# A change to a kernel

A Trainium2 kernel in raw Bass. Each change is traced through the code before it is run; then its result is given, and at the end why.

## The inputs

The reference program's inputs, by name, type and shape:

~~~text
x: float32 [1, 64, 256, 256]
L0_conv_pair: float32 [1, 256, 256, 128]
L0_conv_Wq: float32 [256, 256]
L0_conv_bq: float32 [256]
L0_conv_Wk: float32 [256, 256]
L0_conv_bk: float32 [256]
L0_conv_Wv: float32 [256, 256]
L0_conv_bv: float32 [256]
L0_conv_Wpb: float32 [128, 8]
L0_conv_bpb: float32 [8]
L0_conv_Wo: float32 [256, 256]
L0_conv_bo: float32 [256]
L0_conv_gamma: float32 [256]
L0_conv_beta: float32 [256]
L1_conv_z: float32 [1, 256, 33]
L1_conv_Xw1: float32 [33, 64]
L1_conv_Xb1: float32 [64]
L1_conv_Xw2: float32 [64, 64]
L1_conv_Xb2: float32 [64]
L1_conv_Xw3: float32 [64, 64]
L1_conv_Xb3: float32 [64]
L1_conv_Xwo: float32 [64, 64]
L1_conv_Xfreq: float32 [1, 64]
L1_conv_Yw1: float32 [33, 64]
L1_conv_Yb1: float32 [64]
L1_conv_Yw2: float32 [64, 64]
L1_conv_Yb2: float32 [64]
L1_conv_Yw3: float32 [64, 64]
L1_conv_Yb3: float32 [64]
L1_conv_Ywo: float32 [64, 64]
L1_conv_Yfreq: float32 [1, 64]
L1_conv_bias: float32 [64]
L2_conv_z: float32 [1, 256, 33]
L2_conv_Xw1: float32 [33, 64]
L2_conv_Xb1: float32 [64]
L2_conv_Xw2: float32 [64, 64]
L2_conv_Xb2: float32 [64]
L2_conv_Xw3: float32 [64, 64]
L2_conv_Xb3: float32 [64]
L2_conv_Xwo: float32 [64, 64]
L2_conv_Xfreq: float32 [1, 64]
L2_conv_Yw1: float32 [33, 64]
L2_conv_Yb1: float32 [64]
L2_conv_Yw2: float32 [64, 64]
L2_conv_Yb2: float32 [64]
L2_conv_Yw3: float32 [64, 64]
L2_conv_Yb3: float32 [64]
L2_conv_Ywo: float32 [64, 64]
L2_conv_Yfreq: float32 [1, 64]
L2_conv_bias: float32 [64]
L3_conv_z: float32 [1, 256, 33]
L3_conv_Xw1: float32 [33, 64]
L3_conv_Xb1: float32 [64]
L3_conv_Xw2: float32 [64, 64]
L3_conv_Xb2: float32 [64]
L3_conv_Xw3: float32 [64, 64]
L3_conv_Xb3: float32 [64]
L3_conv_Xwo: float32 [64, 64]
L3_conv_Xfreq: float32 [1, 64]
L3_conv_Yw1: float32 [33, 64]
L3_conv_Yb1: float32 [64]
L3_conv_Yw2: float32 [64, 64]
L3_conv_Yb2: float32 [64]
L3_conv_Yw3: float32 [64, 64]
L3_conv_Yb3: float32 [64]
L3_conv_Ywo: float32 [64, 64]
L3_conv_Yfreq: float32 [1, 64]
L3_conv_bias: float32 [64]
~~~

## The kernel

This version passes the check below.

~~~python
import math
from contextlib import ExitStack
import concourse.bass as bass
from concourse import mybir
import numpy as np
L = 256
D = 256
P = 128
B = L // P
H = 8
HD = D // H
Q = H // 4
C_PAIR = 128
LAYERS = 3
HALF = 64
PAD = L + P
LN_EPS = 1e-5
ROUND = 1.5 * 2.0 ** 23
TWO_PI = (6.28125, 0.0019350051879882812, 3.019916e-07)
PI_BELOW = 3.1415925
PAIR_ROWS = 16
def build(nc, x, xT, pairT, w, wpb, bpb, bcol, brow, zT, w1, w2, fbias, decay, ident, cbias, out):
    fp32 = mybir.dt.float32
    f32r = mybir.dt.float32r
    ALU = mybir.AluOpType
    ACT = mybir.ActivationFunctionType
    N = x.shape[0]
    SCALE = 1.0 / math.sqrt(HD)
    filters_dram = nc.dram_tensor("filters_dram", (LAYERS, P, PAD), fp32, kind="Internal").ap()
    pb_dram = nc.dram_tensor("pb_dram", (H, L, L), fp32, kind="Internal").ap()
    with ExitStack() as ctx:
        def sb(name, shape, dtype=fp32):
            return ctx.enter_context(nc.sbuf_tensor(name, shape, dtype))
        def bank(name):
            return ctx.enter_context(nc.psum_tensor(name, [P, 512], fp32))
        def sem(name):
            return ctx.enter_context(nc.semaphore(name))
        W = sb("W", [P, 4, B, D])
        WS = sb("WS", [P, 4, 2, B, D], f32r)
        wpb_sb = sb("wpb_sb", [P, 32])
        bpb_sb = sb("bpb_sb", [P, 1])
        bcol_sb = sb("bcol_sb", [P, 3, Q])
        bq_scaled = sb("bq_scaled", [P, Q])
        brow_sb = sb("brow_sb", [P, 3, D])
        ident_sb = sb("ident_sb", [P, P])
        cbias_sb = sb("cbias_sb", [P, LAYERS, N])
        minus_half = sb("minus_half", [P, B])
        zT_sb = sb("zT_sb", [P, LAYERS, L])
        w1_sb = sb("w1_sb", [P, LAYERS, HALF])
        w2_sb = sb("w2_sb", [P, 3, LAYERS, HALF])
        fbias_sb = sb("fbias_sb", [P, LAYERS, 4])
        decay_sb = sb("decay_sb", [P, L])
        arg = sb("arg", [P, LAYERS, L])
        turns = sb("turns", [P, LAYERS, L])
        hid = sb("hid", [P, LAYERS, L])
        taps = sb("taps", [P, LAYERS, PAD])
        pair_sb = [sb(f"pair_sb{u}", [P, PAIR_ROWS * L]) for u in range(2)]
        pb_stage = [sb(f"pb_stage{u}", [P, 2, 512]) for u in range(2)]
        PB = sb("PB", [P, H, B, L])
        XT = sb("XT", [P, B, L])
        XR = sb("XR", [P, B, D])
        XTS = sb("XTS", [P, 2, B, L], f32r)
        QK = sb("QK", [P, 2, Q, L])
        QKS = sb("QKS", [P, 4, Q, L], f32r)
        STACK = sb("STACK", [P, 4, 2, Q, L], f32r)
        V = sb("V", [P, B, D])
        PR = sb("PR", [P, H, B, L])
        PT = sb("PT", [P, H, B, L])
        neg_max = sb("neg_max", [P, H, B])
        row_sum = sb("row_sum", [P, H, B])
        inv_sum = sb("inv_sum", [P, H, B])
        AO = sb("AO", [P, 2, Q, L], f32r)
        Y = sb("Y", [P, B, D])
        stats = sb("stats", [P, B, 6])
        mean_var = sb("mean_var", [P, B, 2])
        var_eps = sb("var_eps", [P, B])
        rstd = sb("rstd", [P, B])
        X1 = sb("X1", [P, B, D])
        X = sb("X", [P, B, D])
        U = sb("U", [P, L])
        US = sb("US", [P, 2, L], f32r)
        OUT = sb("OUT", [P, B, D])
        TP = sb("TP", [P, LAYERS, 2, L])
        TYS = sb("TYS", [P, LAYERS, 2, L], f32r)
        S_bank = [bank("S_bank0"), bank("S_bank1")]
        T_bank = [bank("T_bank0"), bank("T_bank1")]
        A_bank = [bank("A_bank0"), bank("A_bank1")]
        C_bank = [bank("C_bank0"), bank("C_bank1")]
        PAIR_BANKS = (T_bank, (A_bank[1], C_bank[1]))
        const_loaded = sem("const_loaded")
        filt_loaded = sem("filt_loaded")
        wpb_loaded = sem("wpb_loaded")
        const_made = sem("const_made")
        ws_ready = sem("ws_ready")
        bq_ready = sem("bq_ready")
        filt_mm = sem("filt_mm")
        filt_step = sem("filt_step")
        filt_sin = sem("filt_sin")
        filt_stored = sem("filt_stored")
        pair_loaded = [sem("pair_loaded0"), sem("pair_loaded1")]
        pb_mm = sem("pb_mm")
        pb_copied = sem("pb_copied")
        pb_stored = [sem("pb_stored0"), sem("pb_stored1")]
        pb_loaded = sem("pb_loaded")
        xt_loaded = sem("xt_loaded")
        xr_loaded = sem("xr_loaded")
        toep_loaded = [sem(f"toep_loaded{l}") for l in range(LAYERS)]
        out_stored = sem("out_stored")
        q_done, q_ready = sem("q_done"), sem("q_ready")
        k_done, k_ready = sem("k_done"), sem("k_ready")
        v_done, v_ready = sem("v_done"), sem("v_ready")
        xts_ready = sem("xts_ready")
        qks_step = sem("qks_step")
        stack_loaded = [sem(f"stack_loaded{c}") for c in range(4)]
        s_done = sem("s_done")
        max_done = sem("max_done")
        exp_done = sem("exp_done")
        inv_done = sem("inv_done")
        norm_done = sem("norm_done")
        t_done = sem("t_done")
        pt_even, pt_odd = sem("pt_even"), sem("pt_odd")
        av_done = sem("av_done")
        ao_high, ao_low = sem("ao_high"), sem("ao_low")
        wo_done = sem("wo_done")
        xr_biased = sem("xr_biased")
        res_done = sem("res_done")
        ln_step = sem("ln_step")
        rstd_ready = sem("rstd_ready")
        x1_ready = sem("x1_ready")
        c_done = sem("c_done")
        u_ready, u_low = sem("u_ready"), sem("u_low")
        tys_step = [sem(f"tys_step{l}") for l in range(LAYERS)]
        x_ready = sem("x_ready")
        dve_idle, pool_idle = sem("dve_idle"), sem("pool_idle")
        def exists(channel):
            return not isinstance(channel, int) or 0 <= channel < N
        def over_channels(eng, step):
            for n in range(3):
                step(n)
            with eng.Fori(3, N - 2) as n:
                step(n)
            for n in range(N - 2, N + 2):
                step(n)
        def wait(eng, s, value):
            if not (isinstance(value, int) and value <= 0):
                eng.wait_ge(s, value)
        def wait_apart(eng, s, value, idle):
            if not (isinstance(value, int) and value <= 0):
                eng.wait_ge(s, value)
                eng.sem_inc(idle, 1)
        def toeplitz_product(psum, lhs, tile, signal):
            for m in range(B):
                cols = slice(m * L, (m + 1) * L)
                nc.tensor.matmul(psum[:, cols], lhs[:, 0, m * P:(m + 1) * P], tile[:, ::-1],
                                 start=True, stop=False)
                last = nc.tensor.matmul(psum[:, m * L + P:(m + 1) * L], lhs[:, 1, m * P:(m + 1) * P],
                                        tile[:, :P - 1:-1], start=False, stop=True)
            last.then_inc(signal, 1)
        def split_toeplitz_product(psum, layer, low_ready, signal):
            def wide(m, up, tp, start=False, stop=False):
                return nc.tensor.matmul(psum[:, m * L:(m + 1) * L], US[:, up, m * P:(m + 1) * P],
                                        TYS[:, layer, tp, ::-1], start=start, stop=stop)
            for m in range(B):
                wide(m, 0, 0, start=True)
                wide(m, 0, 1)
                nc.tensor.matmul(psum[:, m * L + P:(m + 1) * L], U[:, m * P:(m + 1) * P],
                                 TP[:, layer, 1, :P - 1:-1], start=False, stop=False)
                if m == 0:
                    nc.tensor.wait_ge(u_low, low_ready)
                last = wide(m, 1, 0, stop=True)
            last.then_inc(signal, 1)
        PARTS = ((1, 0), (0, 1), (0, 0))
        def project_T(psum, which, signal):
            for m in range(Q):
                for i, (wp, xp) in enumerate(PARTS):
                    for k in range(B):
                        last = nc.tensor.matmul(psum[:, m * L:(m + 1) * L], WS[:, which, wp, k, m * P:(m + 1) * P],
                                                XTS[:, xp, k, :], start=(i + k == 0),
                                                stop=(i + k == len(PARTS) + B - 2))
            last.then_inc(signal, 1)
        def stack(eng, k, c):
            wait(eng, s_done, 8 * (k - 1) + (2 * c + 2))
            eng.wait_ge(qks_step, 4 * k + 4)
            for g, parts in enumerate((slice(0, 3, 2), slice(1, 3, 1), slice(0, 4, 3), slice(1, 4, 2))):
                eng.dma_start(STACK[32 * g:32 * g + 32, c, :, :, :].bitcast(fp32),
                              QKS[32 * c:32 * c + 32, parts, :, :].bitcast(fp32)).then_inc(stack_loaded[c], 16)
        def load_toeplitz(eng, n, layer):
            src = bass.AP(tensor=filters_dram.tensor, offset=filters_dram.offset + n * PAD + layer * P * PAD,
                          ap=[[1, P], [HALF * PAD, 2], [1, L]])
            eng.dma_start(TP[:, layer, :, :], src).then_inc(toep_loaded[layer], 16)
        block = ctx.enter_context(nc.Block())
        @block.sync
        def _(sp):
            def load_pair(u, chunk):
                sp.dma_start(pair_sb[u][:, :], pairT[:, bass.ds(chunk * (PAIR_ROWS * L), PAIR_ROWS * L)])\
                    .then_inc(pair_loaded[u], 16)
            def load_xt(n):
                sp.dma_start(XT[:, :, :], xT[bass.ds(n, 1), :, :].rearrange("a (k p) l -> p (a k) l", p=P))\
                    .then_inc(xt_loaded, 16)
            def load_x(n):
                sp.dma_start(XR[:, :, :], x[bass.ds(n, 1), :, :].rearrange("a (b p) d -> p (a b) d", p=P))\
                    .then_inc(xr_loaded, 16)
            for dst, src in ((zT_sb, zT), (w1_sb, w1), (w2_sb, w2), (fbias_sb, fbias), (decay_sb, decay)):
                sp.dma_start(dst[tuple(slice(None) for _ in src.shape)], src).then_inc(filt_loaded, 16)
            for dst, src in ((wpb_sb, wpb), (bpb_sb, bpb)):
                sp.dma_start(dst[:, :], src).then_inc(wpb_loaded, 16)
            load_pair(0, 0)
            load_pair(1, 1)
            for which in range(4):
                sp.dma_start(W[:, which, :, :], w[which].rearrange("(k p) d -> p k d", p=P)).then_inc(const_loaded, 16)
            for dst, src in ((bcol_sb, bcol), (ident_sb, ident), (cbias_sb, cbias)):
                sp.dma_start(dst[tuple(slice(None) for _ in src.shape)], src).then_inc(const_loaded, 16)
            sp.dma_start(brow_sb[:, :, :], bass.AP(tensor=brow.tensor, offset=brow.offset,
                                                   ap=[[0, P], [D, 3], [1, D]])).then_inc(const_loaded, 16)
            load_xt(0)
            load_x(0)
            def load_pairs(g):
                for u in range(2):
                    sp.wait_ge(pb_mm, 2 * g + (u + 1))
                    load_pair(u, 2 * g + (u + 2))
            def load_pb(b, first, rows, chunks):
                for u in range(2):
                    sp.wait_ge(pb_stored[u], 64 * (chunks // 2))
                src = bass.AP(tensor=pb_dram.tensor, offset=pb_dram.offset + (b * P + first) * L,
                              ap=[[L, rows], [L * L, H], [1, L]])
                sp.dma_start(PB[first:first + rows, :, b, :], src).then_inc(pb_loaded, 16)
            CHUNKS = L // PAIR_ROWS
            half, late = CHUNKS // 4 + 1, CHUNKS // 2 - 1
            with sp.Fori(0, half) as g:
                load_pairs(g)
            load_pb(0, 0, P, CHUNKS // 2)
            with sp.Fori(half, late) as g:
                load_pairs(g)
            sp.wait_ge(xts_ready, 2)
            load_xt(1)
            load_pb(1, 0, P - 2 * PAIR_ROWS, CHUNKS - 2)
            load_pb(1, P - 2 * PAIR_ROWS, 2 * PAIR_ROWS, CHUNKS)
            def step(n):
                def next_toeplitz(layer):
                    if exists(n - 2) and exists(n - 1):
                        sp.wait_ge(c_done, 6 * (n - 2) + (2 * layer + 2))
                        load_toeplitz(sp, n - 1, layer)
                def next_stack(c):
                    if exists(n) and exists(n + 1):
                        stack(sp, n + 1, c)
                next_toeplitz(0)
                next_stack(0)
                next_stack(1)
                if exists(n) and exists(n + 2):
                    sp.wait_ge(xts_ready, 2 * n + 4)
                    load_xt(n + 2)
                next_stack(2)
                next_toeplitz(1)
                if exists(n - 1) and exists(n):
                    sp.wait_ge(res_done, n)
                    load_x(n)
                next_stack(3)
                next_toeplitz(2)
                if exists(n - 2):
                    sp.wait_ge(x_ready, 3 * (n - 2) + 3)
                    sp.dma_start(out[bass.ds(n - 2, 1), :, :].rearrange("a (b p) d -> p (a b) d", p=P),
                                 OUT[:, :, :]).then_inc(out_stored, 16)
            over_channels(sp, step)
            sp.wait_ge(out_stored, 16 * N)
        @block.tensor
        def _(pe):
            def filter_layer(stage):
                if stage:
                    pe.wait_ge(filt_sin, stage)
                for layer in range(LAYERS):
                    dst = S_bank[layer // 2][:, (layer % 2) * L:(layer % 2 + 1) * L]
                    for s in range(2):
                        rows = slice(HALF * s, HALF * (s + 1))
                        lhs = w1_sb[rows, layer, :] if stage == 0 else w2_sb[rows, stage - 1, layer, :]
                        rhs = zT_sb[rows, layer, :] if stage == 0 else hid[rows, layer, :]
                        last = nc.tensor.matmul(dst[rows, :], lhs, rhs, start=True, stop=True)
                last.then_inc(filt_mm, 1)
            def pair_chunk(g, first):
                for u in range(2):
                    pe.wait_ge(pair_loaded[u], 16 * g + 16)
                    if not first:
                        pe.wait_ge(pb_copied, 4 * g + (2 * u - 2))
                    for k in range(2):
                        for c in range(4):
                            run = 4 * k + c
                            last = nc.tensor.matmul(PAIR_BANKS[u][k][32 * c:32 * c + 32, :], wpb_sb[:, :],
                                                    pair_sb[u][:, 512 * run:512 * (run + 1)], start=True, stop=True)
                    last.then_inc(pb_mm, 1)
            pe.wait_ge(filt_loaded, 16 * 5)
            filter_layer(0)
            pe.wait_ge(wpb_loaded, 32)
            for stage in range(1, 4):
                pair_chunk(stage - 1, stage == 1)
                filter_layer(stage)
            pair_chunk(3, False)
            pe.wait_ge(xts_ready, 2)
            pe.wait_ge(ws_ready, 2)
            project_T(C_bank[0], 0, q_done)
            project_T(A_bank[0], 1, k_done)
            with pe.Fori(4, L // PAIR_ROWS // 2) as g:
                pair_chunk(g, False)
            pe.wait_ge(pb_copied, 2 * (L // PAIR_ROWS))
            def scores(n, h):
                if not exists(n):
                    return
                if h % 2 == 0:
                    pe.wait_ge(stack_loaded[h // 2], 64 * n + 64)
                if isinstance(n, int) and n == 0 and h == 0:
                    pe.wait_ge(filt_step, 1 + 3 * 9 + LAYERS)
                wait(pe, max_done, 16 * n + (2 * h - 2))
                for b in range(B):
                    last = nc.tensor.matmul(S_bank[h % 2][:, b * L:(b + 1) * L],
                                            STACK[:, h // 2, 0, h % 2, b * P:(b + 1) * P],
                                            STACK[:, h // 2, 1, h % 2, :], start=True, stop=True)
                last.then_inc(s_done, 1)
            def values(n):
                if not exists(n):
                    return
                pe.wait_ge(k_ready, 2 * n + 2)
                for t in range(B):
                    for i, (wp, xp) in enumerate(PARTS):
                        for k in range(B):
                            last = nc.tensor.matmul(A_bank[0][:, t * D:(t + 1) * D],
                                                    XTS[:, xp, k, t * P:(t + 1) * P], WS[:, 2, wp, k, :],
                                                    start=(i + k == 0), stop=(i + k == len(PARTS) + B - 2))
                last.then_inc(v_done, 1)
            def transposes(n, h):
                if not exists(n):
                    return
                pe.wait_ge(norm_done, 16 * n + (2 * h + 2))
                wait(pe, (pt_even, pt_odd)[h % 2], 4 * n + h // 2)
                for b in range(B):
                    for j in range(B):
                        last = nc.tensor.transpose(T_bank[h % 2][:, j * L + b * P:j * L + (b + 1) * P],
                                                   PR[:, h, b, j * P:(j + 1) * P], ident_sb[:, :])
                last.then_inc(t_done, 1)
            def attend(n, q):
                if not exists(n):
                    return
                pe.wait_ge(pt_even, 4 * n + (2 * q + 2))
                pe.wait_ge(pt_odd, 4 * n + (2 * q + 2))
                if q == 0:
                    pe.wait_ge(v_ready, n + 1)
                    wait(pe, res_done, n)
                else:
                    pe.wait_ge(ao_low, 2 * n + 1)
                for j in range(B):
                    for c in range(4):
                        h = 4 * q + c
                        last = nc.tensor.matmul(A_bank[1][32 * c:32 * c + 32, q * L:(q + 1) * L],
                                                V[:, j, HD * h:HD * (h + 1)], PT[:, h, j, :],
                                                start=(j == 0), stop=(j == B - 1))
                last.then_inc(av_done, 1)
            def project_out(n):
                if not exists(n):
                    return
                pe.wait_ge(ao_low, 2 * n + 2)
                for b in range(B):
                    for i, (wp, ap) in enumerate(PARTS):
                        for k in range(Q):
                            last = nc.tensor.matmul(A_bank[1][:, b * D:(b + 1) * D],
                                                    AO[:, ap, k, b * P:(b + 1) * P], WS[:, 3, wp, k, :],
                                                    start=(i + k == 0), stop=(i + k == len(PARTS) + Q - 2))
                last.then_inc(wo_done, 1)
            def next_q(k):
                if not exists(k):
                    return
                pe.wait_ge(xts_ready, 2 * k + 2)
                wait(pe, u_low, 3 * (k - 3) + 1)
                project_T(C_bank[0], 0, q_done)
            def next_k(k):
                if not exists(k):
                    return
                pe.wait_ge(v_ready, k)
                project_T(A_bank[0], 1, k_done)
            def conv(m, layer, side):
                if not exists(m):
                    return
                if side == 0:
                    pe.wait_ge(toep_loaded[layer], 16 * m + 16)
                    if layer == 0:
                        pe.wait_ge(x1_ready, 2 * m + 2)
                        wait(pe, u_low, 3 * m)
                    else:
                        pe.wait_ge(x_ready, 3 * m + layer)
                    if layer < 2:
                        last_q = 2 * m + 6 + 2 * layer
                        pe.wait_ge(q_ready, min(last_q, 2 * N) if isinstance(m, int) else last_q)
                    toeplitz_product(C_bank[0], X if layer else X1, TP[:, layer, 0, :], c_done)
                else:
                    pe.wait_ge(u_ready, 3 * m + (layer + 1))
                    if layer == 0:
                        wait(pe, x_ready, 3 * m)
                    pe.wait_ge(tys_step[layer], 2 * m + 2)
                    split_toeplitz_product(C_bank[1], layer, 3 * m + (layer + 1), c_done)
            def step(n):
                scores(n, 0)
                values(n)
                transposes(n - 1, 6)
                scores(n, 1)
                transposes(n - 1, 7)
                conv(n - 2, 0, 0)
                scores(n, 2)
                attend(n - 1, 1)
                transposes(n, 0)
                next_q(n + 1)
                scores(n, 3)
                conv(n - 2, 0, 1)
                transposes(n, 1)
                next_k(n + 1)
                scores(n, 4)
                conv(n - 2, 1, 0)
                transposes(n, 2)
                project_out(n - 1)
                scores(n, 5)
                conv(n - 2, 1, 1)
                transposes(n, 3)
                scores(n, 6)
                transposes(n, 4)
                scores(n, 7)
                conv(n - 2, 2, 0)
                attend(n, 0)
                conv(n - 2, 2, 1)
                transposes(n, 5)
            over_channels(pe, step)
        @block.scalar
        def _(act):
            def sine(stage):
                act.wait_ge(filt_step, 1 + 9 * (stage + 1))
                nc.scalar.activation(hid[:, :, :], arg[:, :, :], ACT.Sin).then_inc(filt_sin, 1)
            def pair_chunk(g, first):
                for u in range(2):
                    act.wait_ge(pb_mm, 2 * g + (u + 1))
                    if not first:
                        act.wait_ge(pb_stored[u], 64 * g)
                    for k in range(2):
                        nc.scalar.activation(pb_stage[u][:, k, :], PAIR_BANKS[u][k][:, :], ACT.Identity,
                                             bias=bpb_sb[:, 0:1]).then_inc(pb_copied, 1)
                    act.wait_ge(pb_copied, 4 * g + (2 * u + 2))
                    for c in range(4):
                        dst = bass.AP(tensor=pb_dram.tensor,
                                      offset=pb_dram.offset + (2 * g + u) * (PAIR_ROWS * L) + c * 512,
                                      ap=[[L * L, H], [4 * 512, 2], [1, 512]])
                        act.dma_start(dst, pb_stage[u][32 * c:32 * c + H, :, :]).then_inc(pb_stored[u], 16)
            act.wait_ge(wpb_loaded, 32)
            for stage in range(3):
                sine(stage)
                pair_chunk(stage, stage == 0)
            act.wait_ge(filt_step, 1 + 3 * 9 + LAYERS)
            for layer in range(LAYERS):
                act.dma_start(filters_dram[layer], taps[:, layer, :]).then_inc(filt_stored, 16)
            act.wait_ge(const_loaded, 16 * 8)
            nc.scalar.mul(bq_scaled[:, :], bcol_sb[:, 0, :], SCALE).then_inc(bq_ready, 1)
            pair_chunk(3, False)
            def copy_q(n):
                act.wait_ge(q_done, n + 1)
                wait(act, qks_step, 4 * n - 2)
                for q in range(Q):
                    nc.scalar.activation(QK[:, 0, q, :], C_bank[0][:, q * L:(q + 1) * L], ACT.Identity,
                                         bias=bq_scaled[:, q:q + 1], scale=SCALE).then_inc(q_ready, 1)
            def copy_k(n):
                act.wait_ge(k_done, n + 1)
                wait(act, qks_step, 4 * n)
                for q in range(Q):
                    nc.scalar.activation(QK[:, 1, q, :], A_bank[0][:, q * L:(q + 1) * L], ACT.Identity,
                                         bias=bcol_sb[:, 1, q:q + 1]).then_inc(k_ready, 1)
            act.wait_ge(bq_ready, 1)
            copy_q(0)
            copy_k(0)
            pair_chunk(4, False)
            act.wait_ge(filt_stored, 16 * LAYERS)
            for layer in range(LAYERS):
                load_toeplitz(act, 0, layer)
            for c in range(4):
                stack(act, 0, c)
            with act.Fori(5, L // PAIR_ROWS // 2) as g:
                pair_chunk(g, False)
            def exps(n, h, blocks=range(B)):
                if not exists(n):
                    return
                for b in blocks:
                    act.wait_ge(max_done, 16 * n + (2 * h + b + 1))
                    nc.scalar.activation(PR[:, h, b, :], PR[:, h, b, :], ACT.Exp, bias=neg_max[:, h, b:b + 1],
                                         scale=-1.0, accum_out=row_sum[:, h, b:b + 1]).then_inc(exp_done, 1)
            def copy_v(n):
                if not exists(n):
                    return
                act.wait_ge(v_done, n + 1)
                wait(act, av_done, 2 * n)
                nc.scalar.copy(V[:, :, :], A_bank[0][:, :]).then_inc(v_ready, 1)
            def copy_pt(n, h):
                if not exists(n):
                    return
                act.wait_ge(t_done, 8 * n + (h + 1))
                nc.scalar.copy(PT[:, h, :, :], T_bank[h % 2][:, :]).then_inc((pt_even, pt_odd)[h % 2], 1)
            def copy_ao(n, q):
                if not exists(n):
                    return
                act.wait_ge(av_done, 2 * n + (q + 1))
                nc.scalar.activation(AO[:, 0, q, :], A_bank[1][:, q * L:(q + 1) * L], ACT.Identity,
                                     bias=bcol_sb[:, 2, q:q + 1]).then_inc(ao_high, 1)
            def copy_u(m, layer):
                if not exists(m):
                    return
                act.wait_ge(c_done, 6 * m + (2 * layer + 1))
                nc.scalar.copy(US[:, 0, :], C_bank[0][:, 0:L])
                nc.scalar.copy(U[:, :], C_bank[0][:, L:2 * L]).then_inc(u_ready, 1)
            def step(n):
                exps(n, 0)
                copy_pt(n - 1, 6)
                exps(n, 1)
                copy_u(n - 2, 0)
                exps(n, 2)
                copy_ao(n - 1, 1)
                copy_v(n)
                copy_pt(n, 0)
                if exists(n + 1):
                    copy_q(n + 1)
                exps(n, 3)
                if exists(n + 1):
                    copy_k(n + 1)
                exps(n, 4)
                copy_u(n - 2, 1)
                copy_pt(n, 2)
                exps(n, 5)
                copy_pt(n, 3)
                exps(n, 6, (0,))
                copy_u(n - 2, 2)
                exps(n, 6, (1,))
                copy_pt(n, 4)
                exps(n, 7)
                copy_ao(n, 0)
                copy_pt(n, 5)
            over_channels(act, step)
        @block.vector
        def _(dve):
            steps = [0]
            def chained(ins):
                steps[0] += 1
                ins.then_inc(filt_step, 1)
                dve.wait_ge(filt_step, steps[0])
            chained(nc.vector.memset(taps[:, :, :], 0.0))
            dve.wait_ge(filt_loaded, 16 * 5)
            for stage in range(3):
                dve.wait_ge(filt_mm, stage + 1)
                for layer in range(LAYERS):
                    chained(nc.vector.tensor_scalar(arg[:, layer, :],
                                                    S_bank[layer // 2][:, (layer % 2) * L:(layer % 2 + 1) * L],
                                                    fbias_sb[:, layer, stage:stage + 1], fbias_sb[:, layer, 3:4],
                                                    ALU.add, ALU.mult))
                chained(nc.vector.tensor_scalar(turns[:, :, :], arg[:, :, :], 1.0 / (2.0 * math.pi), ROUND,
                                                ALU.mult, ALU.add))
                chained(nc.vector.tensor_scalar_sub(turns[:, :, :], turns[:, :, :], ROUND))
                for part in TWO_PI:
                    chained(nc.vector.scalar_tensor_tensor(arg[:, :, :], turns[:, :, :], -part, arg[:, :, :],
                                                           ALU.mult, ALU.add))
                chained(nc.vector.tensor_scalar(arg[:, :, :], arg[:, :, :], PI_BELOW, -PI_BELOW, ALU.min, ALU.max))
            dve.wait_ge(filt_mm, 4)
            for layer in range(LAYERS):
                chained(nc.vector.tensor_tensor(taps[:, layer, 0:L],
                                                S_bank[layer // 2][:, (layer % 2) * L:(layer % 2 + 1) * L],
                                                decay_sb[:, :], ALU.mult))
            dve.wait_ge(const_loaded, 16 * 8)
            flat = "p w k d -> p w (k d)"
            nc.vector.tensor_copy(WS[:, :, 0, :, :].rearrange(flat), W[:, :, :, :].rearrange(flat)).then_inc(ws_ready, 1)
            dve.wait_ge(ws_ready, 1)
            nc.vector.tensor_tensor(WS[:, :, 1, :, :].rearrange(flat), W[:, :, :, :].rearrange(flat),
                                    WS[:, :, 0, :, :].bitcast(fp32).rearrange(flat), ALU.subtract).then_inc(ws_ready, 1)
            def split(n, which, ready):
                if not exists(n):
                    return
                dve.wait_ge(ready, 2 * n + 2)
                if which == 0:
                    for c in range(4):
                        wait(dve, stack_loaded[c], 64 * n)
                flat = "p q l -> p (q l)"
                high, low = QKS[:, 2 * which, :, :], QKS[:, 2 * which + 1, :, :]
                nc.vector.tensor_copy(high.rearrange(flat), QK[:, which, :, :].rearrange(flat)).then_inc(qks_step, 1)
                dve.wait_ge(qks_step, 4 * n + (2 * which + 1))
                nc.vector.tensor_tensor(low.rearrange(flat), QK[:, which, :, :].rearrange(flat),
                                        high.bitcast(fp32).rearrange(flat), ALU.subtract).then_inc(qks_step, 1)
            split(0, 0, q_ready)
            split(0, 1, k_ready)
            dve.wait_ge(pb_loaded, 16 * 3)
            def next_image(m, layer):
                dve.wait_ge(c_done, 6 * m + (2 * layer + 2))
                if layer == LAYERS - 1:
                    wait(dve, out_stored, 16 * m)
                dst = OUT if layer == LAYERS - 1 else X
                nc.vector.scalar_tensor_tensor(dst[:, :, :].rearrange("p b d -> p (b d)"),
                                               (X if layer else X1)[:, :, :].rearrange("p b d -> p (b d)"),
                                               cbias_sb[:, layer, bass.ds(m, 1)], C_bank[1][:, :],
                                               ALU.mult, ALU.add).then_inc(x_ready, 1)
            def image(m, layer):
                if exists(m):
                    next_image(m, layer)
            def image_low(m, layer):
                if not exists(m):
                    return
                dve.wait_ge(u_ready, 3 * m + (layer + 1))
                nc.vector.tensor_tensor(US[:, 1, :], C_bank[0][:, 0:L], US[:, 0, :].bitcast(fp32), ALU.subtract)\
                    .then_inc(u_low, 1)
            def maxima(n, h):
                if not exists(n):
                    return
                wait_apart(dve, s_done, 8 * n + (h + 1), dve_idle)
                for b in range(B):
                    nc.vector.tensor_tensor_reduce(out=PR[:, h, b, :], in0=S_bank[h % 2][:, b * L:(b + 1) * L],
                                                   in1=PB[:, h, b, :], scale=-1.0, scalar=3.0e38, op0=ALU.add,
                                                   op1=ALU.min, accum_out=neg_max[:, h, b:b + 1])\
                        .then_inc(max_done, 1)
            def inverse(n, h):
                if not exists(n):
                    return
                dve.wait_ge(exp_done, 16 * n + (2 * h + 2))
                nc.vector.reciprocal(inv_sum[:, h, :], row_sum[:, h, :]).then_inc(inv_done, 1)
            def copy_pt(n, h):
                if not exists(n):
                    return
                dve.wait_ge(t_done, 8 * n + (h + 1))
                nc.vector.tensor_copy(PT[:, h, :, :].rearrange("p j i -> p (j i)"), T_bank[1][:, :])\
                    .then_inc(pt_odd, 1)
            def attention_low(n, q):
                if not exists(n):
                    return
                dve.wait_ge(ao_high, 2 * n + (q + 1))
                nc.vector.scalar_tensor_tensor(AO[:, 1, q, :], A_bank[1][:, q * L:(q + 1) * L],
                                               bcol_sb[:, 2, q:q + 1], AO[:, 0, q, :].bitcast(fp32),
                                               ALU.add, ALU.subtract).then_inc(ao_low, 1)
            def residual(n):
                if not exists(n):
                    return
                dve.wait_ge(wo_done, n + 1)
                dve.wait_ge(xr_biased, n + 1)
                wait(dve, x1_ready, 2 * n)
                nc.vector.tensor_tensor(Y[:, :, :].rearrange("p b d -> p (b d)"), A_bank[1][:, :],
                                        XR[:, :, :].rearrange("p b d -> p (b d)"), ALU.add).then_inc(res_done, 1)
            def statistics(n):
                if not exists(n):
                    return
                dve.wait_ge(res_done, n + 1)
                for b in range(B):
                    nc.vector.bn_stats(stats[:, b, :], Y[:, b, :]).then_inc(ln_step, 1)
            def centre(n):
                if not exists(n):
                    return
                wait_apart(dve, ln_step, 7 * n + 2, dve_idle)
                for b in range(B):
                    nc.vector.bn_aggr(mean_var[:, b, :], stats[:, b, :]).then_inc(ln_step, 1)
                dve.wait_ge(ln_step, 7 * n + 4)
                nc.vector.tensor_scalar_add(var_eps[:, :], mean_var[:, :, 1], LN_EPS).then_inc(ln_step, 1)
                for b in range(B):
                    nc.vector.scalar_tensor_tensor(Y[:, b, :], Y[:, b, :], mean_var[:, b, 0:1], brow_sb[:, 1, :],
                                                   ALU.subtract, ALU.mult).then_inc(ln_step, 1)
            def normalised(n):
                if not exists(n):
                    return
                dve.wait_ge(ln_step, 7 * n + 7)
                dve.wait_ge(rstd_ready, n + 1)
                wait(dve, x_ready, 3 * n - 2)
                for b in range(B):
                    nc.vector.scalar_tensor_tensor(X1[:, b, :], Y[:, b, :], rstd[:, b:b + 1], brow_sb[:, 2, :],
                                                   ALU.mult, ALU.add).then_inc(x1_ready, 1)
            def step(n):
                maxima(n, 0)
                attention_low(n - 1, 0)
                copy_pt(n - 1, 7)
                inverse(n, 0)
                maxima(n, 1)
                maxima(n, 2)
                inverse(n, 1)
                image_low(n - 2, 0)
                inverse(n, 2)
                attention_low(n - 1, 1)
                maxima(n, 3)
                image(n - 2, 0)
                split(n + 1, 0, q_ready)
                inverse(n, 3)
                copy_pt(n, 1)
                maxima(n, 4)
                split(n + 1, 1, k_ready)
                inverse(n, 4)
                image_low(n - 2, 1)
                maxima(n, 5)
                image(n - 2, 1)
                residual(n - 1)
                maxima(n, 6)
                inverse(n, 5)
                statistics(n - 1)
                maxima(n, 7)
                image_low(n - 2, 2)
                inverse(n, 6)
                centre(n - 1)
                inverse(n, 7)
                normalised(n - 1)
                image(n - 2, 2)
            over_channels(dve, step)
        @block.gpsimd
        def _(pool):
            nc.gpsimd.memset(minus_half[:, :], -0.5).then_inc(const_made, 1)
            pool.wait_ge(const_made, 1)
            pool.wait_ge(const_loaded, 16 * 8)
            def split_xt(n):
                wait_apart(pool, xt_loaded, 16 * n + 16, pool_idle)
                wait_apart(pool, v_done, n, pool_idle)
                nc.gpsimd.tensor_scalar(XTS[:, 0, :, :], XT[:, :, :], 1.0, 1.0, ALU.mult, ALU.mult)\
                    .then_inc(xts_ready, 1)
                pool.wait_ge(xts_ready, 2 * n + 1)
                nc.gpsimd.tensor_tensor(XTS[:, 1, :, :], XT[:, :, :], XTS[:, 0, :, :].bitcast(fp32), ALU.subtract)\
                    .then_inc(xts_ready, 1)
            def split_toeplitz(m, layer):
                if not exists(m):
                    return
                wait_apart(pool, toep_loaded[layer], 16 * m + 16, pool_idle)
                wait_apart(pool, c_done, 6 * (m - 1) + (2 * layer + 2), pool_idle)
                nc.gpsimd.tensor_scalar(TYS[:, layer, 0, :], TP[:, layer, 1, :], 1.0, 1.0, ALU.mult, ALU.mult)\
                    .then_inc(tys_step[layer], 1)
                pool.wait_ge(tys_step[layer], 2 * m + 1)
                nc.gpsimd.tensor_tensor(TYS[:, layer, 1, :], TP[:, layer, 1, :],
                                        TYS[:, layer, 0, :].bitcast(fp32), ALU.subtract).then_inc(tys_step[layer], 1)
            split_xt(0)
            split_toeplitz(0, 0)
            def normalise(n, h):
                if not exists(n):
                    return
                wait_apart(pool, inv_done, 8 * n + (h + 1), pool_idle)
                for b in range(B):
                    nc.gpsimd.tensor_scalar(PR[:, h, b, :], PR[:, h, b, :], inv_sum[:, h, b:b + 1], 1.0,
                                            ALU.mult, ALU.mult).then_inc(norm_done, 1)
            def bias_x(n):
                if not exists(n):
                    return
                pool.wait_ge(xr_loaded, 16 * n + 16)
                for b in range(B):
                    last = nc.gpsimd.tensor_tensor(XR[:, b, :], XR[:, b, :], brow_sb[:, 0, :], ALU.add)
                last.then_inc(xr_biased, 1)
            def deviation(n):
                if not exists(n):
                    return
                pool.wait_ge(ln_step, 7 * n + 5)
                nc.gpsimd.tensor_tensor(rstd[:, :], var_eps[:, :], minus_half[:, :], ALU.pow).then_inc(rstd_ready, 1)
            def step(n):
                normalise(n - 1, 7)
                if exists(n + 1):
                    split_xt(n + 1)
                normalise(n, 0)
                split_toeplitz(n - 2, 1)
                normalise(n, 1)
                normalise(n, 2)
                split_toeplitz(n - 2, 2)
                normalise(n, 3)
                if exists(n - 2):
                    split_toeplitz(n - 1, 0)
                bias_x(n - 1)
                normalise(n, 4)
                normalise(n, 5)
                deviation(n - 1)
                normalise(n, 6)
            over_channels(pool, step)
def kernel(**inputs):
    import concourse.bacc as bacc
    from concourse.bass_utils import run_bass_kernel_spmd as run
    a = {k: np.asarray(v) for k, v in inputs.items()}
    f32 = np.float32
    x = a["x"][0]
    n = x.shape[0]
    def on_partitions(blocks, width):
        t = np.zeros((P,) + width, f32)
        for s, per_layer in enumerate(blocks):
            for layer, arr in enumerate(per_layer):
                t[HALF * s:HALF * s + arr.shape[0], layer, :arr.shape[1]] = arr
        return t
    def filt(name):
        return [[a[f"L{layer}_conv_{s}{name}"] for layer in range(1, 4)] for s in "XY"]
    zT = on_partitions([[a[f"L{layer}_conv_z"][0, ::-1].T for layer in range(1, 4)]] * 2, (LAYERS, L))
    w1 = on_partitions(filt("w1"), (LAYERS, HALF))
    w2 = np.stack([on_partitions(filt(k), (LAYERS, HALF)) for k in ("w2", "w3", "wo")], 1)
    fbias = np.zeros((P, LAYERS, 4), f32)
    for k, name in enumerate(("b1", "b2", "b3", "freq")):
        for s, arrs in enumerate(filt(name)):
            for layer, arr in enumerate(arrs):
                fbias[HALF * s:HALF * (s + 1), layer, k] = arr.reshape(-1)
    t = np.linspace(0.0, 1.0, L).astype(f32)
    deltas = np.linspace(math.log(0.01) / 1.5, math.log(0.01) / 0.3, n).astype(f32)
    window = np.exp(-np.abs(deltas)[:, None].astype(np.float64) * t[None, ::-1]).astype(f32)
    decay = np.zeros((P, L), f32)
    decay[0:n] = window / (2 * L)
    decay[HALF:HALF + n] = window
    by_pair = np.arange(D).reshape(4, 2, HD).transpose(1, 0, 2).reshape(D)
    wpb = np.zeros((C_PAIR, 32), f32)
    wpb[:, :H] = a["L0_conv_Wpb"]
    bpb = np.zeros((4, 32), f32)
    bpb[:, :H] = a["L0_conv_bpb"]
    arrays = {
        "x": x,
        "xT": x.transpose(0, 2, 1),
        "pairT": a["L0_conv_pair"][0].transpose(2, 0, 1).reshape(C_PAIR, L * L),
        "w": np.stack([a["L0_conv_Wq"][:, by_pair], a["L0_conv_Wk"][:, by_pair], a["L0_conv_Wv"], a["L0_conv_Wo"]]),
        "wpb": wpb,
        "bpb": bpb.reshape(P, 1),
        "bcol": np.stack([b.reshape(Q, P).T for b in
                          (a["L0_conv_bq"][by_pair], a["L0_conv_bk"][by_pair], a["L0_conv_bv"])], 1),
        "brow": np.stack([a[f"L0_conv_{k}"] for k in ("bo", "gamma", "beta")]),
        "zT": zT, "w1": w1, "w2": w2, "fbias": fbias, "decay": decay,
        "ident": np.eye(P, dtype=f32),
        "cbias": np.broadcast_to(np.stack([a[f"L{layer}_conv_bias"] for layer in range(1, 4)]), (P, LAYERS, n)),
    }
    arrays = {f"in_{k}": np.ascontiguousarray(v) for k, v in arrays.items()}
    nc = bacc.Bacc("TRN2", target_bir_lowering=False, num_devices=1)
    args = [nc.dram_tensor(k, v.shape, mybir.dt.from_np(v.dtype), kind="ExternalInput").ap() for k, v in arrays.items()]
    args.append(nc.dram_tensor("out", (n, L, D), mybir.dt.float32, kind="ExternalOutput").ap())
    build(nc, *args)
    got = run(nc, [arrays], core_ids=[0])
    return got.results[0]["out"].reshape(1, n, L, D)
~~~

## The check

Each version is built for the chip and then run in the instruction-level simulator with its race detector on. The run must end, and the outputs must be finite and agree with the reference within bounds. A version can fail by a data race, a semaphore race, a deadlock, NaN or inf, wrong values, a read of memory that it has not written, or a refusal by the build. The simulator fills memory that was never written with NaN and refuses most reads of bytes that still belong to an earlier tile.

## Change 1, to the kernel above

~~~diff
--- before.py
+++ after.py
@@ -226,13 +226,14 @@
                 sp.dma_start(PB[first:first + rows, :, b, :], src).then_inc(pb_loaded, 16)
             CHUNKS = L // PAIR_ROWS
             half, late = CHUNKS // 4 + 1, CHUNKS // 2 - 1
-            with sp.Fori(0, half) as g:
+            load_pairs(0)
+            sp.wait_ge(xts_ready, 2)
+            load_xt(1)
+            with sp.Fori(1, half) as g:
                 load_pairs(g)
             load_pb(0, 0, P, CHUNKS // 2)
             with sp.Fori(half, late) as g:
                 load_pairs(g)
-            sp.wait_ge(xts_ready, 2)
-            load_xt(1)
             load_pb(1, 0, P - 2 * PAIR_ROWS, CHUNKS - 2)
             load_pb(1, P - 2 * PAIR_ROWS, 2 * PAIR_ROWS, CHUNKS)
             def step(n):
@@ -297,9 +298,6 @@
             pe.wait_ge(ws_ready, 2)
             project_T(C_bank[0], 0, q_done)
             project_T(A_bank[0], 1, k_done)
-            with pe.Fori(4, L // PAIR_ROWS // 2) as g:
-                pair_chunk(g, False)
-            pe.wait_ge(pb_copied, 2 * (L // PAIR_ROWS))
             def scores(n, h):
                 if not exists(n):
                     return
@@ -393,9 +391,16 @@
                         wait(pe, x_ready, 3 * m)
                     pe.wait_ge(tys_step[layer], 2 * m + 2)
                     split_toeplitz_product(C_bank[1], layer, 3 * m + (layer + 1), c_done)
+            values(0)
+            next_q(1)
+            with pe.Fori(4, L // PAIR_ROWS // 2) as g:
+                pair_chunk(g, False)
+            pe.wait_ge(pb_copied, 2 * (L // PAIR_ROWS))
             def step(n):
+                early = isinstance(n, int) and n == 0
                 scores(n, 0)
-                values(n)
+                if not early:
+                    values(n)
                 transposes(n - 1, 6)
                 scores(n, 1)
                 transposes(n - 1, 7)
@@ -403,7 +408,8 @@
                 scores(n, 2)
                 attend(n - 1, 1)
                 transposes(n, 0)
-                next_q(n + 1)
+                if not early:
+                    next_q(n + 1)
                 scores(n, 3)
                 conv(n - 2, 0, 1)
                 transposes(n, 1)
@@ -468,13 +474,15 @@
             copy_q(0)
             copy_k(0)
             pair_chunk(4, False)
+            stack(act, 0, 0)
+            stack(act, 0, 1)
+            with act.Fori(5, L // PAIR_ROWS // 2) as g:
+                pair_chunk(g, False)
+            stack(act, 0, 2)
+            stack(act, 0, 3)
             act.wait_ge(filt_stored, 16 * LAYERS)
             for layer in range(LAYERS):
                 load_toeplitz(act, 0, layer)
-            for c in range(4):
-                stack(act, 0, c)
-            with act.Fori(5, L // PAIR_ROWS // 2) as g:
-                pair_chunk(g, False)
             def exps(n, h, blocks=range(B)):
                 if not exists(n):
                     return
@@ -508,8 +516,8 @@
             def step(n):
                 exps(n, 0)
                 copy_pt(n - 1, 6)
+                copy_u(n - 2, 0)
                 exps(n, 1)
-                copy_u(n - 2, 0)
                 exps(n, 2)
                 copy_ao(n - 1, 1)
                 copy_v(n)
@@ -668,8 +676,8 @@
                 inverse(n, 0)
                 maxima(n, 1)
                 maxima(n, 2)
+                image_low(n - 2, 0)
                 inverse(n, 1)
-                image_low(n - 2, 0)
                 inverse(n, 2)
                 attention_low(n - 1, 1)
                 maxima(n, 3)
@@ -687,8 +695,8 @@
                 maxima(n, 6)
                 inverse(n, 5)
                 statistics(n - 1)
+                image_low(n - 2, 2)
                 maxima(n, 7)
-                image_low(n - 2, 2)
                 inverse(n, 6)
                 centre(n - 1)
                 inverse(n, 7)
@@ -719,7 +727,6 @@
                 nc.gpsimd.tensor_tensor(TYS[:, layer, 1, :], TP[:, layer, 1, :],
                                         TYS[:, layer, 0, :].bitcast(fp32), ALU.subtract).then_inc(tys_step[layer], 1)
             split_xt(0)
-            split_toeplitz(0, 0)
             def normalise(n, h):
                 if not exists(n):
                     return
@@ -749,8 +756,7 @@
                 normalise(n, 2)
                 split_toeplitz(n - 2, 2)
                 normalise(n, 3)
-                if exists(n - 2):
-                    split_toeplitz(n - 1, 0)
+                split_toeplitz(n - 1, 0)
                 bias_x(n - 1)
                 normalise(n, 4)
                 normalise(n, 5)
~~~

### Trace

1. The diff in order:
   - SP: `load_pairs(0)` is peeled off. The `xts_ready` 2 wait and `load_xt(1)` (buffer XT, semaphore `xt_loaded`) move up behind it, and the loop becomes `Fori(1, half)`.
   - PE: `values(0)` (A_bank[0], `v_done`) and `next_q(1)` (C_bank[0], `q_done`) move ahead of pair chunks 4..7. `step` skips both at n=0.
   - ACT: stacks 0 and 1 of channel 0 go before chunks 5..7, and stacks 2 and 3 after them. The `filt_stored` wait and the three Toeplitz loads go last.
   - ACT: `copy_u(n - 2, 0)` goes before `exps(n, 1)`.
   - DVE: `image_low(n-2, 0)` goes before `inverse(n, 1)`, and `image_low(n-2, 2)` before `maxima(n, 7)`.
   - Pool: `split_toeplitz(0, 0)` at the start is removed, and the guard `if exists(n - 2)` is dropped.

2. SP. CHUNKS=16, half=5, late=7. The peeled g=0, then 1..4, then 5..6 load chunks 2..15, each once. The moved wait needs `xts_ready` 2 from Pool's `split_xt(0)`. That needs `const_loaded` 128 and `xt_loaded` 16, all from DMAs issued above this point. `load_xt(1)` overwrites XT only after both `split_xt(0)` reads completed. Pool's wait for 16 on `xt_loaded` passed before the second load was issued, so the counts do not mix.

3. Can PE stall for ever in front of chunk 4? `values(0)` waits `k_ready` 2. ACT gives it in `copy_k(0)`, ahead of its own `pair_chunk(4, False)`, and that needs only `k_done` 1, already issued by PE. `next_q(1)` waits `xts_ready` 4. Pool runs `split_xt(0)`, then in step 0 `normalise(-1, 7)` (absent), then `split_xt(1)`, which waits `xt_loaded` 32 and `v_done` 1. The load is issued after SP's g=0, which needs only `pb_mm` 2 from chunk group 0. SP first meets group 4's `pb_mm` 9 at g=4, later than `load_xt(1)`. The old Pool line `split_toeplitz(0, 0)` would have stood in the way, since the Toeplitz load now follows chunk 7, but it is removed. No cycle exists here.

4. Memory for the early products. A_bank[0] held K of channel 0; `k_ready` 2 means both reads finished. C_bank[0] held Q of channel 0. Does `next_q(1)` overwrite it before `copy_q(0)` has read it? Its u_low argument is 3·(1−3)+1 = −5, so no wait is emitted. PE has already waited `k_ready` 2, whose increments come from ACT instructions after `copy_q(0)`. The Trainium skill gives ScalarE a strict FIFO queue, and `copy_u` likewise signals two copies by the last one, so the read is ordered. The pair banks are T_bank, A_bank[1] and C_bank[1], disjoint from both.

5. XTS: `split_xt(1)` writes it after `v_done` 1, and the Q, K and V products of channel 0 all precede that signal on PE, where matmuls complete in order. `next_k(1)` still waits `v_ready` 1, given by `copy_v(0)` in ACT step 0, and follows `next_q(1)`'s `xts_ready` 4. Counts: `v_done` is 1 after `values(0)`, and `q_done` is 2 after `next_q(1)`; step 0 adds neither again, so `copy_q(1)` waits for 2 correctly. At n=1, `values(1)` brings `v_done` to 2. A symbolic n makes `early` false. S_bank is untouched, so the `filt_step` 31 wait in `scores(0, 0)` still guards it, and `pb_copied` 32 still precedes `step`.

6. ACT stacks. `stack(act, 0, 0)` skips the negative s_done wait and waits `qks_step` 4, which DVE reaches through `split(0, 0)` and `split(0, 1)`, both before its `pb_loaded` 48 wait. Chunk loading therefore continues. All four c get 4·16 = 64 before ACT enters its steps. SP's `stack(1, c)` first waits s_done 2c+2, behind PE's `stack_loaded[c]` 64, so the two batches of increments do not mix. DVE's `split(1, 0)` waits 64 on all four before changing QKS. The late Toeplitz loads still follow `filt_stored` 48.

7. Pool Toeplitz. n=0 gives m=−1, skipped. n=1 gives m=0: wait `toep_loaded[0]` 16, the c_done argument is −4, then `tys_step[0]` 1 and 2. n=2 gives m=1 as before. n=N gives N−1, and n=N+1 gives N, skipped. Each channel is split once. Is TP layer 0 reloaded before Pool reads it? SP's load of channel 1 waits c_done 2, from `conv(0, 0, 1)`, which waits `tys_step[0]` 2. That orders the read first, and the first TYS reader is behind the same wait.

8. `copy_u(n-2, 0)` before `exps(n, 1)`, at n=5, m=3: it waits c_done 19 from `conv(3, 0, 0)`. PE's path there is scores(5,1) (`max_done` 80, from channel 4), transposes(4,7) (`norm_done` 80, from exps and inverse of step 4), and conv's `x1_ready` 8, `u_low` 9 and `q_ready` 12. All come from step 4, with `copy_pt(4, 6)` ahead on ACT and `normalise(4, 7)` first on Pool. Nothing needs exps(5,1). On DVE, `image_low(3, 0)` follows maxima(5,2), whose scores need, of DVE's step 5, only `max_done` 82, from maxima(5,0). PE's attend and transposes(5,0) need inverse(5,0), already issued. This closes.

9. `image_low(n-2, 2)` ahead of `maxima(n, 7)`, n=5: it waits `u_ready` 12, so ACT `copy_u(3, 2)`, so c_done 23 from `conv(3, 2, 0)`, which PE issues after scores(5,7). Does that score need maxima 7? It waits `max_done` 16·5+12 = 92, maxima 0..5. ACT before the copy needs `exps(5, 6, (0,))`, `max_done` 93, the first block of maxima 6, placed ahead of image_low. PE's transposes(5,4) need inverse(5,4), also ahead, and `pt_even` 22 from ACT's `copy_pt(5, 2)`, earlier in ACT's order. The conv needs `x_ready` 11, from `image(3, 1)`, ahead too. Pool before normalise(5,4) needs c_done 20 (`conv(3, 0, 1)`) and an XR load, both independent. No wait reaches maxima(5,7).

10. Data under those moves: US[:, 0], U and the conv products in C_bank[0] are still rewritten only after c_done or u_low of the previous user. DVE reads C_bank[0] after ACT's `u_ready`, and the next PE writer waits u_low, so the banks do not collide. At the tail, n=N and N+1 drop scores, maxima and exps, leaving conv, copy_u, image_low and image in the same relative order.

11. Every suspicion closed. The riskiest new access is PE's early overwrite of C_bank[0] in `next_q(1)`, closed by `pe.wait_ge(k_ready, 2 * n + 2)` in `values(0)` together with ScalarE's order. The riskiest new wait is `xts_ready` 4 before chunk 4, closed by the earlier `load_xt(1)`. The forecast is that the run ends with correct values.

Verdict before the run: it passes the check (chance of passing: 88 in 100).

### Result

The version passed the check.

## Why change 1 passed

A near version deadlocked:

~~~text
DeadlockException: Deadlock detected!
simulate(): machine quiescent with 29 timeline(s) still parked — deadlock:
  core 0 I-1946: parked on SemWait { wait: SyncWait { sync_type: semaphore, id: 112, ant_name: Some("pb_mm"), wait_mode: sem_ge_imm, wait_value: Some(9), wait_reg: None }, receive_overhead_ns: 4 }
  core 0 I-2625: parked on SemWait { wait: SyncWait { sync_type: semaphore, id: 116, ant_name: Some("pb_loaded"), wait_mode: sem_ge_imm, wait_value: Some(48), wait_reg: None }, receive_overhead_ns: 11 }
[cut]
~~~

From that version to this one:

~~~diff
--- before.py
+++ after.py
@@ -728,5 +728,4 @@
                                         TYS[:, layer, 0, :].bitcast(fp32), ALU.subtract).then_inc(tys_step[layer], 1)
             split_xt(0)
-            split_toeplitz(0, 0)
             def normalise(n, h):
                 if not exists(n):
@@ -758,6 +757,5 @@
                 split_toeplitz(n - 2, 2)
                 normalise(n, 3)
-                if exists(n - 2):
-                    split_toeplitz(n - 1, 0)
+                split_toeplitz(n - 1, 0)
                 bias_x(n - 1)
                 normalise(n, 4)
~~~

Three orders, on PE, ACT and Pool, close a ring in the near version's prologue. PE now runs `next_q(1)` before chunk 4, so it waits `xts_ready` 4, the second half of Pool's `split_xt(1)`. ACT now issues `load_toeplitz(act, 0, layer)` only after chunks 4 to 7, and its chunk 4 waits `pb_mm` 2·4+1 = 9.

In the near version Pool still had `split_toeplitz(0, 0)` before its steps, waiting `toep_loaded[0]` 16. Pool waited for ACT's load, ACT for PE's chunk 4, and PE for Pool's later `split_xt(1)`.

The message fits. One instruction is parked on `pb_mm` 9; ACT's chunk 4 and SP's `load_pairs` at g=4 both wait for that value, and the id does not say which this is. The wait on `pb_loaded` 48 is DVE's `dve.wait_ge(pb_loaded, 16 * 3)`, downstream of the stalled chunks. The PE and Pool members are likely, since the message is cut.

The passing version deletes the early call and drops `if exists(n - 2):`, so channel 0 is split at n=1, after `split_xt(1)` and `split_xt(2)`. `conv(0, 0, 1)` first uses it at n=2, behind `tys_step[0]` 2. SP's early `load_xt(1)`, behind only `pb_mm` 2 and `xts_ready` 2, keeps the other input free.

The deciding rule comes from the code: each engine meets its waits in program order, so a wait must not precede work that its own increment depends on.

On a chip. No chip run of this version is shown, and a pass in the simulator leaves that open.

The trace in hindsight. The forecast was right. One clause is false: step 8 says that PE's attend needs inverse(5,0). At n=5 `attend(n - 1, 1)` is attend(4,1), which waits `pt_even` 20, `pt_odd` 20 and `ao_low` 9, all of channel 4; only transposes(5,0) needs inverse(5,0). The conclusion stands, since both come after conv(3,0,0) and scores(5,2) on PE. Step 3 decided it: it followed `xts_ready` 4 back to `xt_loaded` 32 and `v_done` 1, and named the removed `split_toeplitz(0, 0)` as the line that "would have stood in the way". The near run shows that deadlock. Step 7 supplied the other half, m=0 at n=1 and each channel split once. The recounted values agree: `pb_mm` 9, u_low argument −5, `filt_step` 31, `pb_copied` 32, `c_done` 19, 20 and 23, `max_done` 92 and 93. The pass settles, in the simulator only, the doubts in steps 4, 8 and 9 about the C_bank[0] overwrite and the moved copies. No step rested on left-out lines.

To carry over. When a prologue hoists work on one engine and delays a load on another, follow each hoisted wait to the engine that increments it, and check every wait which that engine meets first, including those on the delayed load. If a split is moved into the loop, check also that its guard admits the first channel before that channel's first reader.
